# Windowed attention plus top-two expert feed-forward on normalised tokens, with residual

A Trainium2 kernel in Tile, and a series of changes to it. Each change is traced through the code, then its result is given.

The kernel normalises eight sequences of 512 tokens, keeps the normalised rows in `row_all` and turns them into `xnT` for the matmuls. Attention runs as one generator per batch: four projection stages, then five stages for each of four 128-token windows, with two generators taken in turn by `in_turn`. Routing picks two experts per token, `send` scatters the rows into `xg` by expert, and `experts` walks 71 slots of 128 rows, loading weights and adding scaled results into `out` by accumulating DMA. The eight PSUM banks are split over `ps_s` (four), `ps_h` (two), `ps_m` and `ps_t` (one each). PE instructions keep their written order under `manual_schedule`, while tracked tile accesses, slot releases and the manual edges in `measure`, `add`, `send` and `fetch` order the rest.

## The inputs

The reference program's inputs, by name, type and shape:

~~~text
L0_attn_x: float32 [8, 512, 256]
L0_attn_w_qkv: float32 [256, 768]
L0_attn_b_qkv: float32 [768]
L0_attn_w_out: float32 [256, 256]
L0_attn_b_out: float32 [256]
L0_ffn_w12: float32 [8, 1024, 256]
L0_ffn_w3: float32 [8, 256, 512]
L0_ffn_gate_w: float32 [8, 256]
~~~

## The kernel

This version passes the check below.

~~~python
from contextlib import ExitStack
import concourse.bass as bass
import concourse.tile as tile
from concourse import mybir
from concourse.masks import make_identity
from concourse._compat import with_exitstack
F32 = mybir.dt.float32
I32 = mybir.dt.int32
AF = mybir.ActivationFunctionType
ALU = mybir.AluOpType
AX = mybir.AxisListType
PSUM = bass.MemoryType.PSUM
DRAM = bass.MemoryType.DRAM
PE = mybir.EngineType.PE
SP = mybir.EngineType.SP
P = 128
B, L, C = 8, 512, 256
HEADS, D = 16, 16
W, STRIDE = 128, 64
NWIN = L // W
LQ = (NWIN - 1) * STRIDE + W
E, FF = 8, 512
KC = C // P
FC = FF // P
NT = L // P
HP = 32
NJ = P // HP
NG = HEADS // NJ
ND = NG // 2
VW = 18
NPAIR = HEADS // 2
VBUFS = 2
EPS = 1e-5
MASKED = -1e38
TT = B * NT
SLOTS = 2 * TT + E - 1
W3AT = KC * 2 * FF
EW = W3AT + FC * C
ROW = C + 4
GROUPS = ((0, 2), (2, 5), (5, 8))
TG = 3 * NT
SCAN = 8
REGION = B * L + P
SPARE = E * REGION
BEYOND = 1e6
FIRST, SECOND = (-(-(2 * b * L - E * (P - 1)) // P) for _, b in GROUPS[:2])
EARLY = 8
LEAD = 2
TILE_US = 5.5
REST = 1
@with_exitstack
def tile_attn_moe_block(
    ctx: ExitStack,
    tc: tile.TileContext,
    x: bass.AP,
    w_qk: bass.AP,
    b_qk: bass.AP,
    w_v: bass.AP,
    b_v: bass.AP,
    w_out: bass.AP,
    b_out: bass.AP,
    w12t: bass.AP,
    w3t: bass.AP,
    gate_wt: bass.AP,
    out: bass.AP,
):
    nc = tc.nc
    const = ctx.enter_context(tc.tile_pool(name="const", bufs=1))
    res = ctx.enter_context(tc.tile_pool(name="res", bufs=1))
    small = ctx.enter_context(tc.tile_pool(name="small", bufs=2))
    k5 = ctx.enter_context(tc.tile_pool(name="k5", bufs=4))
    we = ctx.enter_context(tc.tile_pool(name="we", bufs=3))
    k2 = ctx.enter_context(tc.tile_pool(name="k2", bufs=12))
    k1 = ctx.enter_context(tc.tile_pool(name="k1", bufs=12))
    ps_s = ctx.enter_context(tc.tile_pool(name="ps_s", bufs=4, space=PSUM))
    ps_h = ctx.enter_context(tc.tile_pool(name="ps_h", bufs=2, space=PSUM))
    ps_m = ctx.enter_context(tc.tile_pool(name="ps_m", bufs=1, space=PSUM))
    ps_t = ctx.enter_context(tc.tile_pool(name="ps_t", bufs=1, space=PSUM))
    dram = ctx.enter_context(tc.tile_pool(name="dram", bufs=1, space=DRAM))
    xg = dram.tile([SPARE + P, ROW], F32, name="xg")
    sums = out.rearrange("b l c -> (b l) c")
    row_all = res.tile([P, TT, ROW], F32, name="row_all")
    xnT = [res.tile([P, KC, L], F32, tag=f"xnT{b}", name=f"xnT{b}") for b in range(B)]
    def load(b, t0, t1):
        nc.sync.dma_start(
            out=row_all[:, b * NT + t0 : b * NT + t1, :C],
            in_=x[b, t0 * P : t1 * P].rearrange("(t p) c -> p t c", p=P),
        )
    for b in range(2):
        for t in range(0, NT, 2):
            load(b, t, t + 2)
    wqk_in = we.tile([P, EW], F32, tag="we", name="wqk_in")[:, : KC * 2 * NG * P]
    nc.sync.dma_start(
        out=wqk_in.rearrange("p (k m) -> p k m", k=KC),
        in_=w_qk.rearrange("(k p) s g m -> p k (s g m)", p=P),
    )
    for b in range(2, B):
        load(b, 0, NT)
    wv_in = k5.tile([P, KC, HEADS, VW], F32, tag="k5", name="wv_in")
    nc.sync.dma_start(
        out=wv_in.rearrange("p k h d -> p k (h d)"),
        in_=w_v.rearrange("(k p) m -> p k m", p=P),
    )
    eps = const.tile([P, 1], F32, name="eps")
    nc.gpsimd.memset(eps, EPS)
    gw = const.tile([P, KC, P], F32, name="gw")
    nc.gpsimd.memset(gw, 0.0)
    nc.scalar.dma_start(
        out=gw[:, :, :E], in_=gate_wt.rearrange("(k p) e -> p k e", p=P)
    )
    bqk = const.tile([P, 2 * NG], F32, name="bqk")
    nc.scalar.dma_start(out=bqk, in_=b_qk)
    bv_in = k5.tile([P, HEADS * VW], F32, tag="k5", name="bv_in")
    nc.sync.dma_start(out=bv_in, in_=b_v.partition_broadcast(P))
    wo = const.tile([P, KC, C], F32, name="wo")
    for c in range(NG):
        nc.sync.dma_start(
            out=wo[c * HP : (c + 1) * HP],
            in_=w_out.rearrange("(c k r) m -> c r k m", c=NG, k=KC)[c],
        )
    bo = const.tile([P, C], F32, name="bo")
    nc.sync.dma_start(out=bo, in_=b_out.partition_broadcast(P))
    added = [
        nc.sync.dma_start(
            out=sums.rearrange("(p r) c -> p (r c)", p=P),
            in_=x.rearrange("b (q r) c -> (b q) (r c)", q=P // B),
        )
    ]
    ident = const.tile([P, P], F32, name="ident")
    make_identity(nc, ident)
    nc.gpsimd.iota(
        row_all[:, :, C : C + 1].bitcast(I32),
        pattern=[[P, TT], [0, 1]],
        base=0,
        channel_multiplier=1,
    )
    order = const.tile([P, E], F32, name="order")
    for e in range(E):
        nc.gpsimd.memset(order[:, e : e + 1], float(e - E))
    region = const.tile([P, E], F32, name="region")
    for e in range(E):
        nc.gpsimd.memset(region[:, e : e + 1], float(e * REGION))
    afteri = const.tile([P, E], I32, name="afteri")
    nc.gpsimd.iota(afteri, pattern=[[REGION, E]], base=0, channel_multiplier=1)
    after = const.tile([P, E], F32, name="after")
    nc.gpsimd.tensor_copy(after, afteri)
    ones = const.tile([P, P], F32, name="ones")
    nc.gpsimd.memset(ones, 1.0)
    earlier = const.tile([P, P], F32, name="earlier")
    nc.gpsimd.affine_select(
        out=earlier,
        in_=ones,
        compare_op=ALU.is_gt,
        fill=0.0,
        base=0,
        pattern=[[1, P]],
        channel_multiplier=-1,
    )
    none = const.tile([P, E, ROW], F32, name="none")
    nc.vector.memset(none, 0.0)
    nc.gpsimd.iota(
        none[:, 0, C : C + 1].bitcast(I32), pattern=[[0, 1]], base=0, channel_multiplier=1
    )
    nc.scalar.dma_start(out=xg[SPARE:], in_=none[:, 0, :])
    pairi = const.tile([P, 2], I32, name="pairi")
    nc.gpsimd.iota(pairi, pattern=[[P, 2]], base=0, channel_multiplier=1)
    pair = const.tile([P, 2], F32, name="pair")
    nc.gpsimd.tensor_copy(pair, pairi)
    placei = k2.tile([P, P], I32, tag="k2", name="placei")
    nc.gpsimd.iota(placei, pattern=[[1, P]], base=1, channel_multiplier=0)
    places = const.tile([P, P], F32, name="places")
    nc.gpsimd.tensor_copy(places, placei)
    counti = const.tile([P, SLOTS], I32, name="counti")
    nc.gpsimd.iota(counti, pattern=[[1, SLOTS]], base=0, channel_multiplier=0)
    count = const.tile([P, SLOTS], F32, name="count")
    nc.gpsimd.tensor_copy(count, counti)
    scan = []
    for i in range(2):
        t = const.tile([P, SCAN + 1 + TG, E], F32, tag=f"scan{i}", name=f"scan{i}")
        nc.gpsimd.memset(t[:, : SCAN + 1, :], 0.0)
        scan.append(t)
    tiles = []
    shift = const.tile([P, E], F32, name="shift")
    nc.gpsimd.memset(shift, BEYOND)
    for i in range(2):
        t = const.tile([P, E + E], F32, tag=f"tiles{i}", name=f"tiles{i}")
        nc.gpsimd.memset(t[:, :E], 0.0)
        tiles.append(t)
    mpads = []
    for i in range(2):
        mpad = const.tile([P, NG, P], F32, tag=f"mpad{i}", name=f"mpad{i}")
        nc.gpsimd.memset(mpad, 0.0)
        mpads.append(mpad)
    vs = []
    for i in range(VBUFS):
        v = const.tile([P, NPAIR, 2 * HP], F32, tag=f"v{i}", name=f"v{i}")
        nc.gpsimd.memset(v, 0.0)
        vs.append(v)
    wqk = const.tile([P, KC, 2, ND, P], F32, name="wqk")
    wide = wqk_in.rearrange("p (k a g j r) -> p k a g j r", k=KC, a=2, g=NG, j=NJ)
    for k in range(KC):
        for a in range(2):
            for d in range(ND):
                nc.gpsimd.tensor_copy(
                    wqk[:, k, a, d, :].rearrange("p (j s r) -> p s j r", j=NJ, s=2),
                    wide[:, k, a, 2 * d : 2 * d + 2, :, :D],
                )
    own = const.tile([P, 2], F32, name="own")
    halves = ident.rearrange("p (j s r) -> p j s r", j=NJ, s=2)
    swap = k2.tile([P, NJ, 2, D], F32, tag="k2", name="swap")
    for i in range(2):
        nc.vector.tensor_reduce(own[:, i : i + 1], halves[:, :, i, :], AX.XY, ALU.add)
        nc.vector.tensor_copy(swap[:, :, i, :], halves[:, :, 1 - i, :])
    own_q = const.tile([P, 2], F32, name="own_q")
    nc.vector.tensor_scalar(own_q, own, D**-0.5, None, ALU.mult)
    bqk_s = const.tile([P, 2 * NG], F32, name="bqk_s")
    swapped = ps_m.tile([P, 512], F32, tag="m", name="swapped")
    nc.tensor.matmul(
        swapped[:, : 2 * NG],
        swap.rearrange("p j s r -> p (j s r)"),
        bqk,
        start=True,
        stop=True,
    )
    nc.vector.tensor_copy(bqk_s, swapped[:, : 2 * NG])
    bq = const.tile([P, 2, NG], F32, name="bq")
    for i, b_ in enumerate((bqk, bqk_s)):
        nc.vector.tensor_scalar(bq[:, i, :], b_[:, :NG], D**-0.5, None, ALU.mult)
    wv = const.tile([P, KC, HEADS, D], F32, name="wv")
    nc.gpsimd.tensor_copy(wv, wv_in[:, :, :, :D])
    bv = small.tile([P, KC, NG, 2 * D], F32, tag="bv", name="bv", bufs=1)
    bv_heads = bv_in.rearrange("p (c k s d) -> p k c s d", c=NG, k=KC, s=2)
    for k in range(KC):
        nc.gpsimd.tensor_copy(
            bv[:, k].rearrange("p c (s d) -> p c s d", s=2), bv_heads[:, k, :, :, :D]
        )
    sides = ps_t.tile([P, 2, C], F32, tag="t", name="sides")
    def pass_bias():
        pb = ps_h.tile([P, 512], F32, tag="h", name="pb")
        for k in range(KC):
            nc.tensor.transpose(
                pb[:, k * P : (k + 1) * P], bv[:, k].rearrange("p c d -> p (c d)"), ident
            )
        bvs = small.tile([P, KC * P], F32, tag="bvs", name="bvs", bufs=1)
        nc.scalar.copy(bvs, pb[:, : KC * P])
        pb = ps_h.tile([P, 512], F32, tag="h", name="pb")
        for k in range(KC):
            nc.tensor.matmul(
                pb[:, :C],
                bvs[:, k * P : (k + 1) * P],
                wo[:, k, :],
                start=(k == 0),
                stop=(k == KC - 1),
            )
        nc.vector.tensor_tensor(bo, pb[:, :C], bo, ALU.add)
    norms = []
    def measure(b, behind=None):
        xn = row_all[:, b * NT : (b + 1) * NT, :C]
        mv = small.tile([P, NT, 2], F32, tag="mv", name="mv")
        for t in range(NT):
            st = small.tile([P, 6], F32, tag="st", name="st")
            stats = nc.vector.bn_stats(st, xn[:, t, :])
            if behind is not None:
                in_order(stats, behind)
            nc.vector.bn_aggr(mv[:, t, :], st)
        rstd = const.tile([P, NT], F32, tag=f"rstd{b}", name=f"rstd{b}")
        nc.scalar.activation(rstd, mv[:, :, 1], AF.Sqrt, bias=eps)
        nc.vector.reciprocal(rstd, rstd)
        off = const.tile([P, NT], F32, tag=f"off{b}", name=f"off{b}")
        nc.vector.scalar_tensor_tensor(
            off, mv[:, :, 0], -1.0, rstd, ALU.mult, ALU.mult
        )
        norms.append((rstd, off))
    def turn_tokens(b):
        xn = row_all[:, b * NT : (b + 1) * NT, :C]
        rstd, off = norms[b]
        for t in range(NT):
            if t % 2:
                nc.scalar.activation(
                    xn[:, t, :],
                    xn[:, t, :],
                    AF.Identity,
                    bias=off[:, t : t + 1],
                    scale=rstd[:, t : t + 1],
                )
            else:
                nc.vector.tensor_scalar(
                    xn[:, t, :],
                    xn[:, t, :],
                    rstd[:, t : t + 1],
                    off[:, t : t + 1],
                    ALU.mult,
                    ALU.add,
                )
        for k in range(KC):
            pt = ps_s.tile([P, L], F32, tag="s", name="pt")
            for t in range(NT):
                nc.tensor.transpose(
                    pt[:, t * P : (t + 1) * P], xn[:, t, k * P : (k + 1) * P], ident
                )
            if k % 2:
                nc.vector.tensor_copy(xnT[b][:, k, :], pt)
            else:
                nc.scalar.copy(xnT[b][:, k, :], pt)
    def gate(b):
        scores = ps_s.tile([P, NT, P], F32, tag="s", name="scores")
        for t in range(NT):
            for k in range(KC):
                nc.tensor.matmul(
                    scores[:, t, :],
                    xnT[b][:, k, t * P : (t + 1) * P],
                    gw[:, k, :],
                    start=(k == 0),
                    stop=(k == KC - 1),
                )
        return scores[:, :, :E]
    def desk(t, name):
        return small.tile([P, TG + 1, E], F32, tag=name, name=name)[:, :t, :]
    def row(t, name, dtype=F32):
        return small.tile([P, TG], dtype, tag=name, name=name)[:, :t]
    def over_e(t):
        return t.unsqueeze(2).to_broadcast([P, t.shape[-1], E])
    def part(n, name):
        return (
            const.tile([P, n], I32, name=f"expert_{name}"),
            const.tile([P, n], I32, name=f"begin_{name}"),
            const.tile([P, n], F32, name=f"less_{name}"),
        )
    ends = (FIRST, SECOND, SLOTS)
    parts = [
        part(n - m, f"part{j}") for j, (m, n) in enumerate(zip((0,) + ends[:-1], ends))
    ]
    def group_of(i):
        return sum(i >= end for end in ends[:-1])
    def entry(i):
        j = group_of(i)
        return parts[j], i - (0, FIRST, SECOND)[j]
    def choose(group, scores):
        t0, t = group[0] * NT, (group[1] - group[0]) * NT
        order_b = order.unsqueeze(1).to_broadcast([P, t, E])
        s, hit, one1, rest, one2, both = (
            desk(t, n) for n in ("s", "hit", "one1", "rest", "one2", "both")
        )
        m1, m2, first = row(t, "m1"), row(t, "m2"), row(t, "first")
        rows = row_all[:, t0 : t0 + t, :]
        def first_best(sc, m, one, first):
            nc.vector.tensor_tensor(hit, sc, over_e(m), ALU.is_ge)
            nc.vector.tensor_tensor(hit, hit, order_b, ALU.mult)
            nc.vector.tensor_reduce(first, hit, AX.X, ALU.min)
            nc.vector.tensor_tensor(one, order_b, over_e(first), ALU.is_equal)
        for i, part in enumerate(scores):
            nc.vector.tensor_copy(s[:, i * NT : (i + 1) * NT, :], part)
        nc.vector.tensor_reduce(m1, s, AX.X, ALU.max)
        first_best(s, m1, one1, rows[:, :, C + 1])
        nc.vector.scalar_tensor_tensor(rest, one1, MASKED, s, ALU.mult, ALU.add)
        nc.vector.tensor_reduce(m2, rest, AX.X, ALU.max)
        nc.vector.tensor_tensor(m1, m1, m2, ALU.subtract)
        nc.scalar.activation(rows[:, :, C + 2], m1, AF.Tanh, scale=0.5)
        nc.vector.tensor_scalar(
            rows[:, :, C + 3], rows[:, :, C + 2], -0.5, 0.5, ALU.mult, ALU.add
        )
        first_best(rest, m2, one2, first)
        nc.vector.tensor_tensor(both, one1, one2, ALU.add)
        nc.vector.tensor_copy(scan[0][:, SCAN + 1 : SCAN + 1 + t, :], both)
        step, a = 1, 0
        while step <= t:
            nc.vector.tensor_tensor(
                scan[1 - a][:, SCAN : SCAN + 1 + t, :],
                scan[a][:, SCAN : SCAN + 1 + t, :],
                scan[a][:, SCAN - step : SCAN + 1 + t - step, :],
                ALU.add,
            )
            step, a = 2 * step, 1 - a
        before = desk(t + 1, "before")
        nc.vector.tensor_copy(before, scan[a][:, SCAN : SCAN + 1 + t, :])
        ranked = nc.vector.tensor_copy(scan[0][:, SCAN, :], before[:, t, :])
        return ranked, t0, t, one1, one2, both, before
    idle = const.tile([P, 2, E], F32, name="idle")
    def note_idle(both, rank):
        others = small.tile([P, 2, E], F32, tag="others", name="others", bufs=1)
        nc.vector.tensor_scalar(others, both[:, :2, :], -1.0, 1.0, ALU.mult, ALU.add)
        nc.vector.scalar_tensor_tensor(
            idle,
            rank[:, : 2 * E].rearrange("p (t e) -> p t e", e=E),
            -1.0,
            pair.unsqueeze(2).to_broadcast([P, 2, E]),
            ALU.mult,
            ALU.add,
        )
        nc.vector.scalar_tensor_tensor(idle, idle, 1.0, others, ALU.add, ALU.mult)
    def idle_tokens(total):
        inverse = small.tile([P, E], F32, tag="inverse", name="inverse", bufs=1)
        for e0 in range(0, E, NG):
            token = bank("token").rearrange("p (e q) -> p e q", q=P)
            for e in range(e0, e0 + NG):
                if e % 2 == 0:
                    at = k2.tile([P, 2, 2, P], F32, tag="k2", name="at")
                    nc.vector.tensor_tensor(
                        at,
                        places.unsqueeze(1).unsqueeze(1).to_broadcast([P, 2, 2, P]),
                        idle[:, :, e : e + 2]
                        .rearrange("p t e -> p e t")
                        .unsqueeze(3)
                        .to_broadcast([P, 2, 2, P]),
                        ALU.is_equal,
                    )
                for t in range(2):
                    nc.tensor.matmul(
                        token[:, e - e0, :],
                        at[:, e % 2, t, :],
                        pair[:, t : t + 1].to_broadcast([P, P]),
                        start=(t == 0),
                        stop=(t == 1),
                    )
            nc.vector.tensor_copy(inverse[:, e0 : e0 + NG], token[:, :, 0])
        some, few = (
            small.tile([P, E], F32, tag=n, name=n, bufs=1) for n in ("some", "few")
        )
        nc.vector.tensor_scalar(some, inverse, pair[:, :1], None, ALU.subtract)
        nc.vector.tensor_scalar(few, total, float(P), None, ALU.is_lt)
        nc.vector.tensor_tensor(some, some, few, ALU.mult)
        nc.vector.tensor_scalar(
            none[:, :, C].bitcast(I32), some, pair[:, :1], None, ALU.add
        )
    def place(t0, t, one1, one2, both, before):
        pr = bank("rank")[:, : t * E]
        nc.tensor.matmul(
            pr,
            ones,
            before[:, :t, :].rearrange("p t e -> p (t e)"),
            start=True,
            stop=False,
        )
        nc.tensor.matmul(
            pr, earlier, both.rearrange("p t e -> p (t e)"), start=False, stop=True
        )
        slot = desk(t, "slot")
        nc.vector.tensor_tensor(
            slot,
            pr.rearrange("p (t e) -> p t e", e=E),
            region.unsqueeze(1).to_broadcast([P, t, E]),
            ALU.add,
        )
        found = []
        for i, one in enumerate((one1, one2)):
            at, ix = row(t, "at"), row(t, f"ix{i}", I32)
            nc.vector.tensor_tensor(one, one, slot, ALU.mult)
            nc.vector.tensor_reduce(at, one, AX.X, ALU.add)
            nc.vector.tensor_copy(ix, at)
            found.append(ix)
        if t0 == 0:
            note_idle(both, pr)
        return t0, t, found
    def running(held):
        nc.vector.tensor_copy(tiles[0][:, E:], held)
        step, i = 1, 0
        while step < E:
            nc.vector.tensor_tensor(
                tiles[1 - i][:, E:],
                tiles[i][:, E:],
                tiles[i][:, E - step : 2 * E - step],
                ALU.add,
            )
            step, i = 2 * step, 1 - i
        return tiles[i][:, E:]
    def table(n, part, held, taken):
        expert, begin, less = part
        nc.vector.tensor_scalar(
            shift[:, : E - 1], held[:, : E - 1], float(-P), float(REGION), ALU.mult, ALU.add
        )
        if taken is not None:
            skip = small.tile([P, E], F32, tag="skip", name="skip", bufs=1)
            nc.vector.tensor_tensor(
                skip[:, : E - 1], taken[:, 1:], taken[:, : E - 1], ALU.subtract
            )
            nc.vector.scalar_tensor_tensor(
                shift[:, : E - 1],
                skip[:, : E - 1],
                float(P),
                shift[:, : E - 1],
                ALU.mult,
                ALU.add,
            )
        upto = running(held)
        past = small.tile([P, SLOTS, E], F32, tag="past", name="past", bufs=1)[:, :n, :]
        nc.vector.tensor_tensor(
            past,
            count[:, :n].unsqueeze(2).to_broadcast([P, n, E]),
            upto.unsqueeze(1).to_broadcast([P, n, E]),
            ALU.is_ge,
        )
        nc.vector.tensor_reduce(less, past[:, :, : E - 1], AX.X, ALU.add)
        nc.vector.tensor_copy(expert, less)
        nc.vector.tensor_scalar(less, less, float(-E), None, ALU.add)
        nc.vector.tensor_tensor(
            past, past, shift.unsqueeze(1).to_broadcast([P, n, E]), ALU.mult
        )
        to = small.tile([P, SLOTS], F32, tag="to", name="to", bufs=1)[:, :n]
        nc.vector.tensor_reduce(to, past, AX.X, ALU.add)
        nc.vector.scalar_tensor_tensor(to, count[:, :n], float(P), to, ALU.mult, ALU.add)
        if taken is not None:
            begun = small.tile([P, 1], F32, tag="begun", name="begun", bufs=1)
            nc.vector.tensor_scalar(begun, taken[:, :1], float(P), None, ALU.mult)
            nc.vector.tensor_scalar(to, to, begun, None, ALU.add)
        nc.vector.tensor_scalar(begin, to, float(SPARE), None, ALU.min)
    used = const.tile([P, 1 + E], F32, name="used")
    nc.gpsimd.memset(used, 0.0)
    wholes = [const.tile([P, E], F32, tag=f"whole{j}", name=f"whole{j}") for j in range(2)]
    def totals(before, t):
        total = bank("total")[:, :E]
        nc.tensor.matmul(total, ones, before[:, t, :], start=True, stop=True)
        return total
    def fill(total, most, off):
        full = small.tile([P, E, TT], F32, tag="full", name="full", bufs=1)[:, :, :most]
        rows = small.tile([P, E], F32, tag="rows", name="rows", bufs=1)
        nc.vector.tensor_scalar(rows, total, off, None, ALU.add)
        nc.vector.scalar_tensor_tensor(
            full,
            count[:, :most].unsqueeze(1).to_broadcast([P, E, most]),
            float(P),
            rows.unsqueeze(2).to_broadcast([P, E, most]),
            ALU.mult,
            ALU.is_lt,
        )
        held = small.tile([P, E], F32, tag="held", name="held", bufs=1)
        nc.vector.tensor_reduce(held, full, AX.X, ALU.add)
        return held
    def full_tiles(j, before, t):
        taken = wholes[j - 1] if j else None
        held = fill(totals(before, t), GROUPS[j][1] * NT, float(1 - P))
        if j:
            nc.vector.tensor_tensor(held, held, taken, ALU.subtract)
        n = ends[j] - (ends[j - 1] if j else 0)
        table(n, parts[j], held, taken)
        nc.vector.tensor_scalar(used[:, 1:], running(held), float(n), None, ALU.min)
        nc.vector.tensor_tensor(wholes[j], used[:, 1:], used[:, :E], ALU.subtract)
        if j:
            nc.vector.tensor_tensor(wholes[j], wholes[j], taken, ALU.add)
    def other_tiles(before, t):
        total = totals(before, t)
        beyond = small.tile([P, E], F32, tag="beyond", name="beyond", bufs=1)
        beyond_i = small.tile([P, E], I32, tag="beyond_i", name="beyond_i", bufs=1)
        nc.vector.tensor_tensor(beyond, total, after, ALU.add)
        nc.vector.tensor_copy(beyond_i, beyond)
        rows = small.tile([P, E], F32, tag="all_rows", name="all_rows", bufs=1)
        nc.vector.tensor_copy(rows, total)
        idle_tokens(rows)
        total = rows
        held = fill(total, TT, 0.0)
        nc.vector.tensor_tensor(held, held, wholes[1], ALU.subtract)
        table(SLOTS - SECOND, parts[2], held, wholes[1])
        return beyond_i
    def in_order(ins, other):
        tc.add_manual_dep(
            ins.ins,
            other.ins.name,
            mybir.DependencyInfo(
                mybir.DependencyClass.NoSync, mybir.DependencyReason.SCHED_ONLY
            ),
            reason="order of issue",
        )
    def add(dma):
        tc.add_manual_dep(
            dma.ins,
            added[-1].ins.name,
            mybir.DependencyInfo(
                mybir.DependencyClass.Sync, mybir.DependencyReason.DATA
            ),
            reason="sums in the same rows",
        )
        if last is not None and sent:
            in_order(dma, sent[-1])
        added.append(dma)
    sent, counts, last = [], [], None
    def send(rows, ix):
        i = nc.gpsimd.indirect_dma_start(
            out=xg,
            out_offset=bass.IndirectOffsetOnAxis(ap=ix, axis=0),
            in_=rows,
            in_offset=None,
        )
        if sent:
            tc.declare_no_dep(i.ins, group="sent", reason="no two rows go to one place")
        tc.add_to_no_dep_group("sent", i.ins)
        for j in range(len(counts)):
            tc.declare_no_dep(i.ins, group=f"full{j}", reason="no row of these tiles")
            tc.add_to_no_dep_group(f"full{j}", i.ins)
        if last is not None:
            in_order(i, added[-1])
            tc.add_manual_dep(
                i.ins,
                last.ins.name,
                mybir.DependencyInfo(
                    mybir.DependencyClass.Sync, mybir.DependencyReason.DATA
                ),
                reason="few at a time",
            )
        sent.append(i)
    def rows_of(t0, t, found):
        return [
            (row_all[:, t0 + i, :], ix[:, i : i + 1]) for i in range(t) for ix in found
        ]
    unused = const.tile([P, W], F32, name="unused")
    banks = [(ps_m, "m"), (ps_h, "h"), (ps_h, "h")]
    def bank(name):
        banks.append(banks.pop(0))
        pool, tag = banks[-1]
        return pool.tile([P, 512], F32, tag=tag, name=name)
    def attention(b):
        qT = k5.tile([P, NG, LQ], F32, tag="k5", name=f"qT{b}")
        kT = k5.tile([P, NG, LQ], F32, tag="k5", name=f"kT{b}")
        for d in range(ND):
            for side, dst in ((0, qT), (1, kT)):
                pq = bank("pq")
                for k in range(KC):
                    nc.tensor.matmul(
                        pq[:, :LQ],
                        wqk[:, k, side, d, :],
                        xnT[b][:, k, :LQ],
                        start=(k == 0),
                        stop=(k == KC - 1),
                    )
                for i, b_ in enumerate((bqk, bqk_s)):
                    g = 2 * d + i
                    bias = b_[:, side * NG + g : side * NG + g + 1]
                    if side == 0 and len(banks) > 1:
                        nc.scalar.activation(
                            dst[:, g, :],
                            pq[:, :LQ],
                            AF.Identity,
                            bias=bq[:, i, g : g + 1],
                            scale=own_q[:, i : i + 1],
                        )
                    elif side == 0:
                        nc.vector.tensor_scalar(
                            dst[:, g, :],
                            pq[:, :LQ],
                            bias,
                            own_q[:, i : i + 1],
                            ALU.add,
                            ALU.mult,
                        )
                    else:
                        nc.scalar.activation(
                            dst[:, g, :],
                            pq[:, :LQ],
                            AF.Identity,
                            bias=bias,
                            scale=own[:, i : i + 1],
                        )
                yield
        for n in range(NWIN):
            yield from window(b, n, qT, kT)
        add(
            nc.gpsimd.dma_start(
                out=out[b].rearrange("(t p) c -> p t c", p=P),
                in_=row_all[:, b * NT : (b + 1) * NT, :C],
                accum_op=ALU.add,
            )
        )
    def window(b, n, qT, kT):
        w0 = n * STRIDE
        pv = bank("pval")
        for k in range(KC):
            nc.tensor.matmul(
                pv[:, :C],
                xnT[b][:, k, w0 : w0 + W],
                wv[:, k].rearrange("p h d -> p (h d)"),
                start=(k == 0),
                stop=(k == KC - 1),
            )
        v = vs[b % VBUFS]
        nc.scalar.copy(
            v.rearrange("p a (u d) -> p a u d", d=D)[:, :, ::3, :],
            pv[:, :C].rearrange("p (a u d) -> p a u d", a=NPAIR, d=D),
        )
        mpad = mpads[b % 2]
        scs = [ps_s.tile([P, NG, W], F32, tag="s", name=f"sc{j}") for j in range(NJ)]
        for g in range(NG):
            for j in range(NJ):
                rows = slice(j * HP, (j + 1) * HP)
                nc.tensor.matmul(
                    scs[j][:, g, :],
                    qT[rows, g, w0 : w0 + W],
                    kT[rows, g, w0 : w0 + W],
                    start=True,
                    stop=True,
                )
        for j in range(NJ):
            at = j * HP + D
            nc.vector.tensor_reduce(
                mpad.rearrange("p (d s) c -> p d (s c)", s=2)[:, :, at : at + P - D + 1 : P - D],
                scs[j].rearrange("p (d s) k -> p d s k", s=2),
                AX.X,
                ALU.max,
                negate=True,
            )
        total = small.tile([P, KC, NG, 2], F32, tag="total", name="total")
        def sums_of(j):
            k, side = divmod(j, 2)
            for g in range(NG):
                at = j * HP + (1 - g % 2) * D
                nc.scalar.activation(
                    unused,
                    scs[j][:, g, :],
                    AF.Exp,
                    bias=mpad[:, g, at : at + 1],
                    accum_out=total[:, k, g, side : side + 1],
                )
        for j in range(NJ // 2):
            sums_of(j)
        yield
        pm = bank("pm")
        for g in range(NG):
            nc.tensor.transpose(pm[:, g * P : (g + 1) * P], mpad[:, g, :], ident)
        qa = k2.tile([P, NG, W], F32, tag="k2", name="qa")
        nc.vector.tensor_tensor(
            qa, pm.rearrange("p (g q) -> p g q", g=NG), qT[:, :, w0 : w0 + W], ALU.add
        )
        for j in range(NJ // 2, NJ):
            sums_of(j)
        nc.vector.reciprocal(total, total)
        share = k1.tile([P, KC, NG * 2, D], F32, tag="k1", name="share")
        nc.vector.tensor_copy(
            share.rearrange("p k a d -> p (k a) d"),
            total.rearrange("p k g s -> p (k g s)").unsqueeze(2).to_broadcast([P, HEADS, D]),
        )
        yield
        sts = [ps_s.tile([P, NG, W], F32, tag="s", name=f"scT{j}") for j in range(NJ)]
        for g in range(NG):
            for j in range(NJ):
                rows = slice(j * HP, (j + 1) * HP)
                nc.tensor.matmul(
                    sts[j][:, g, :],
                    kT[rows, g, w0 : w0 + W],
                    qa[rows, g, :],
                    start=True,
                    stop=True,
                )
        prs = []
        for j in range(NJ):
            pr = k2.tile([P, NG, W], F32, tag="k2", name="pr")
            nc.scalar.activation(pr, sts[j], AF.Exp)
            prs.append(pr)
        turned = bank("shares")[:, :C]
        for k in range(KC):
            nc.tensor.transpose(
                turned[:, k * P : (k + 1) * P],
                share[:, k].rearrange("p a d -> p (a d)"),
                ident,
            )
        shares = k1.tile([P, KC, W], F32, tag="k1", name="shares")
        nc.scalar.copy(shares.rearrange("p k q -> p (k q)"), turned)
        yield
        po = bank("po").rearrange("p (k q) -> p k q", q=W)[:, :KC, :]
        for j in range(NJ):
            k, side = divmod(j, 2)
            for g in range(NG):
                nc.tensor.matmul(
                    po[g * HP : (g + 1) * HP, k, :],
                    v[:, g * KC + k, side * HP : (side + 1) * HP],
                    prs[j][:, g, :],
                    start=(j == 0),
                    stop=(j == NJ - 1),
                    skip_group_check=True,
                )
        oT = k1.tile([P, KC, W], F32, tag="k1", name="oT")
        nc.vector.tensor_tensor(oT, po, shares, ALU.mult)
        yield
        pp = bank("pp")
        for k in range(KC):
            nc.tensor.matmul(
                pp[:, :C], oT[:, k, :], wo[:, k, :], start=(k == 0), stop=(k == KC - 1)
            )
        nc.vector.tensor_tensor(row_all[:, b * NT + n, :C], pp[:, :C], bo, ALU.add)
        yield
    def in_turn(gens):
        gens = list(gens)
        live = [gens.pop(0), gens.pop(0)]
        rounds = 0
        while live:
            for g in list(live):
                if rounds in range(2 * ND, 2 * ND + LEAD) and g is live[1]:
                    continue
                if next(g, live) is live:
                    live.remove(g)
                    if gens:
                        live.append(gens.pop(0))
                else:
                    yield
            rounds += 1
    def fetch(i):
        g = k1.tile([P, ROW], F32, tag="k1", name="xgt")
        (_, begin, _), k = entry(i)
        at = nc.values_load(
            begin[0:1, k : k + 1],
            engines=(SP,),
            min_val=0,
            max_val=SPARE,
            skip_runtime_bounds_check_because="SPARE at most",
        )
        dma = nc.sync.dma_start(out=g, in_=xg[bass.ds(at, P), :])
        j = group_of(i)
        if j < len(ends) - 1:
            tc.declare_no_dep(
                dma.ins, group=f"full{j}", reason="no row of these tiles is among those sent later"
            )
            tc.add_to_no_dep_group(f"full{j}", dma.ins)
        assert len(counts) > j
        for s in sent[: counts[j]]:
            tc.add_manual_dep(
                dma.ins,
                s.ins.name,
                mybir.DependencyInfo(
                    mybir.DependencyClass.Sync, mybir.DependencyReason.DATA
                ),
                reason="rows of any tile may come with any of these",
            )
        return g
    def turn(g):
        for k in range(KC):
            nc.tensor.transpose(
                sides[:, 0, k * P : (k + 1) * P], g[:, k * P : (k + 1) * P], ident
            )
        gT = k1.tile([P, KC, P], F32, tag="k1", name="xgT")
        nc.scalar.copy(gT.rearrange("p k t -> p (k t)"), sides[:, 0])
        return gT
    def weights(i):
        (expert, _, _), k = entry(i)
        e = nc.values_load(
            expert[0:1, k : k + 1],
            engines=(SP,),
            min_val=0,
            max_val=E - 1,
            skip_runtime_bounds_check_because="a count of at most E - 1",
        )
        w = we.tile([P, EW], F32, tag="we", name="we")
        nc.sync.dma_start(
            out=w[:, :W3AT].rearrange("p (k h) -> p k h", k=KC),
            in_=w12t[bass.ds(e, 1)].rearrange("o (k p) h -> p (o k) h", p=P),
        )
        nc.sync.dma_start(
            out=w[:, W3AT:].rearrange("p (k c) -> p k c", k=FC),
            in_=w3t[bass.ds(e, 1)].rearrange("o (k p) c -> p (o k) c", p=P),
        )
        return w
    def hidden(gT, w, half):
        nonlocal last
        p = ps_h.tile([P, FC, P], F32, tag="h", name=f"h{half + 1}")
        for f in range(FC):
            for k in range(KC):
                at = k * 2 * FF + half * FF + f * P
                product = nc.tensor.matmul(
                    p[:, f, :],
                    w[:, at : at + P],
                    gT[:, k, :],
                    start=(k == 0),
                    stop=(k == KC - 1),
                )
        last = product
        return p.rearrange("p f t -> p (f t)")
    def gated(ph):
        s = k2.tile([P, FF], F32, tag="k2", name="tanh")
        nc.scalar.activation(s, ph[0], AF.Tanh, scale=0.5)
        nc.vector.scalar_tensor_tensor(s, s, 1.0, ph[0], ALU.add, ALU.mult)
        hid = k2.tile([P, FF], F32, tag="k2", name="hid")
        nc.vector.tensor_tensor(hid, ph[1], s, ALU.mult)
        return hid
    def project(i, g, hid, w):
        py = sides[:, 1]
        for f in range(FC):
            nc.tensor.matmul(
                py,
                hid[:, f * P : (f + 1) * P],
                w[:, W3AT + f * C : W3AT + (f + 1) * C],
                start=(f == 0),
                stop=(f == FC - 1),
            )
        (_, _, less), k = entry(i)
        wt = small.tile([P, 2], F32, tag="wt", name="wt")
        nc.vector.scalar_tensor_tensor(
            wt[:, 0:1],
            g[:, C + 1 : C + 2],
            less[:, k : k + 1],
            g[:, C + 2 : C + 3],
            ALU.is_equal,
            ALU.mult,
        )
        nc.vector.tensor_scalar(
            wt[:, 1:2], wt[:, 0:1], g[:, C + 3 : C + 4], 0.5, ALU.add, ALU.mult
        )
        y = k1.tile([P, C], F32, tag="k1", name="y")
        nc.vector.tensor_scalar(y, py, wt[:, 1:2], None, ALU.mult)
        add(
            nc.gpsimd.indirect_dma_start(
                out=sums,
                out_offset=bass.IndirectOffsetOnAxis(
                    ap=g[:, C : C + 1].bitcast(I32), axis=0
                ),
                in_=y,
                in_offset=None,
                compute_op=ALU.add,
            )
        )
    def experts():
        ws = [weights(0), weights(1)]
        got = [fetch(0), fetch(1)]
        turned = turn(got[0])
        before = None
        for i in range(SLOTS):
            if i + 2 in ends[:-1]:
                send_all(1 + ends.index(i + 2))
            if i + 2 < SLOTS:
                got.append(fetch(i + 2))
            ph = [hidden(turned, ws[i], 0)]
            yield 1.8
            if i + 1 < SLOTS:
                following = turn(got[i + 1])
            if i + 1 == SLOTS:
                project(*before)
            ph.append(hidden(turned, ws[i], 1))
            hid = gated(ph)
            yield 2.0
            if before is not None and i + 1 < SLOTS:
                project(*before)
            if i + 2 < SLOTS:
                ws.append(weights(i + 2))
            yield 1.7
            before = (i, got[i], hid, ws[i])
            turned = following
        project(*before)
    with tc.manual_schedule(engines={PE}):
        stages = in_turn(attention(b) for b in range(B))
        n_stages = B * (2 * ND + 5 * NWIN)
        done = 0
        def stage(n):
            nonlocal done
            for _ in range(n):
                next(stages)
                done += 1
        (b0, b1), (b2, b3), (b4, b5) = GROUPS
        for b in range(b1):
            measure(b)
        for b in range(b1):
            turn_tokens(b)
        ranked, *chosen = choose(GROUPS[0], [gate(b) for b in range(b1)])
        stage(EARLY)
        for r in rows_of(*place(*chosen)):
            send(*r)
        counts.append(len(sent))
        for b in range(b2, b3):
            measure(b, ranked if b > b2 else None)
            if b == b2:
                full_tiles(0, chosen[-1], chosen[1])
        scores = []
        for b in range(b2, b3):
            turn_tokens(b)
            scores.append(gate(b))
        pass_bias()
        _, *chosen = choose(GROUPS[1], scores)
        waiting = rows_of(*place(*chosen))
        banks[:] = [(ps_m, "m")]
        def others():
            nonlocal chosen
            measure(b4)
            yield
            full_tiles(1, chosen[-1], chosen[1])
            yield
            scores = []
            for b in range(b4, b5):
                turn_tokens(b)
                if b + 1 < b5:
                    measure(b + 1)
                yield
                scores.append(gate(b))
                yield
            _, *chosen = choose(GROUPS[2], scores)
            for _ in range(5):
                yield
            later = rows_of(*place(*chosen))
            yield
            yield
            beyond = other_tiles(chosen[-1], chosen[1])
            later.extend((none[:, e, :], beyond[:, e : e + 1]) for e in range(E))
            send_all(1)
            waiting.extend(later)
            yield
        steps = others()
        def send_all(j):
            if j == 2:
                for _ in steps:
                    pass
            while waiting and len(counts) <= j:
                send(*waiting.pop(0))
            if len(counts) <= j:
                counts.append(len(sent))
        due, at, sends = 0.0, 0.0, 0.0
        for us in experts():
            at += us
            due += us * (n_stages - EARLY) / ((SLOTS - REST) * TILE_US)
            while due >= 1.0 and done < n_stages:
                stage(1)
                due -= 1.0
            next(steps, None)
            if len(counts) == 1:
                sends += us * (counts[0] * 3 / 2) / ((FIRST - 2) * TILE_US)
            else:
                sends += us * (counts[0] * 2) / ((SECOND - FIRST - 2) * TILE_US)
            while sends >= 1.0 and waiting:
                send(*waiting.pop(0))
                sends -= 1.0
            sends = min(sends, 1.0)
            if done == n_stages:
                next(stages, None)
def kernel(
    L0_attn_x,
    L0_attn_w_qkv,
    L0_attn_b_qkv,
    L0_attn_w_out,
    L0_attn_b_out,
    L0_ffn_w12,
    L0_ffn_w3,
    L0_ffn_gate_w,
):
    import numpy as np
    import concourse.bacc as bacc
    from concourse.bass_utils import run_bass_kernel_spmd
    w_qkv = np.asarray(L0_attn_w_qkv).reshape(C, 3, HEADS, D)
    b_qkv = np.asarray(L0_attn_b_qkv).reshape(3, HEADS, D)
    f32 = np.float32
    w_qk = np.zeros((C, 2, HEADS, HP), f32)
    w_qk[..., :D] = w_qkv[:, :2]
    b_qk = np.zeros((2, HEADS, HP), f32)
    b_qk[..., :D] = b_qkv[:2]
    b_qk[1, :, D] = 1.0
    w_v = np.zeros((C, HEADS, VW), f32)
    w_v[..., :D] = w_qkv[:, 2]
    b_v = np.zeros((HEADS, VW), f32)
    b_v[..., :D] = b_qkv[2]
    b_v[:, D] = 1.0
    ins = {
        "x": np.asarray(L0_attn_x),
        "w_qk": w_qk.reshape(C, 2, NG, P),
        "b_qk": b_qk.reshape(2 * NG, P).T,
        "w_v": w_v.reshape(C, HEADS * VW),
        "b_v": b_v.reshape(HEADS * VW),
        "w_out": np.asarray(L0_attn_w_out),
        "b_out": np.asarray(L0_attn_b_out),
        "w12t": np.asarray(L0_ffn_w12).transpose(0, 2, 1),
        "w3t": np.asarray(L0_ffn_w3).transpose(0, 2, 1),
        "gate_wt": np.asarray(L0_ffn_gate_w).T,
    }
    nc = bacc.Bacc("TRN2", target_bir_lowering=False, num_devices=1)
    arrays, args = {}, []
    for name, a in ins.items():
        a = np.ascontiguousarray(a)
        arrays[f"in_{name}"] = a
        args.append(
            nc.dram_tensor(
                f"in_{name}", a.shape, mybir.dt.from_np(a.dtype), kind="ExternalInput"
            ).ap()
        )
    args.append(nc.dram_tensor("out_0", (B, L, C), F32, kind="ExternalOutput").ap())
    with tile.TileContext(nc) as tc:
        tile_attn_moe_block(tc, *args)
    r = run_bass_kernel_spmd(nc, [arrays], core_ids=[0])
    return r.results[0]["out_0"]
~~~

## The check

Each version is built for the chip and then run in the instruction-level simulator with its race detector on. The run must end, and the outputs must be finite and agree with the reference within bounds. A version can fail by a data race (a PSUM bank conflict among them), a semaphore race, a deadlock, NaN or inf, wrong values, a read of memory that it has not written, or a refusal by the build. The simulator fills memory that was never written with NaN and refuses most reads of bytes that still belong to an earlier tile. Tile gives a tile its slot at its first write; tiles of one tag take their slots in the order in which the code first writes them, while other ready work may be reordered; a deadlock over slots is found when the kernel is built.

## Change 1, to the kernel above

~~~diff
--- before.py
+++ after.py
@@ -45,7 +45,6 @@
 BEYOND = 1e6
 FIRST, SECOND = (-(-(2 * b * L - E * (P - 1)) // P) for _, b in GROUPS[:2])
 EARLY = 8
-LEAD = 2
 TILE_US = 5.5
 REST = 1
 @with_exitstack
@@ -752,7 +751,7 @@
         shares = k1.tile([P, KC, W], F32, tag="k1", name="shares")
         nc.scalar.copy(shares.rearrange("p k q -> p (k q)"), turned)
         yield
-        po = bank("po").rearrange("p (k q) -> p k q", q=W)[:, :KC, :]
+        po = ps_s.tile([P, NG, W], F32, tag="s", name="po")[:, :KC, :]
         for j in range(NJ):
             k, side = divmod(j, 2)
             for g in range(NG):
@@ -775,20 +774,15 @@
         nc.vector.tensor_tensor(row_all[:, b * NT + n, :C], pp[:, :C], bo, ALU.add)
         yield
     def in_turn(gens):
-        gens = list(gens)
-        live = [gens.pop(0), gens.pop(0)]
-        rounds = 0
-        while live:
+        live, gens = [], list(gens)
+        while gens or live:
+            while gens and len(live) < 2:
+                live.append(gens.pop(0))
             for g in list(live):
-                if rounds in range(2 * ND, 2 * ND + LEAD) and g is live[1]:
-                    continue
                 if next(g, live) is live:
                     live.remove(g)
-                    if gens:
-                        live.append(gens.pop(0))
                 else:
                     yield
-            rounds += 1
     def fetch(i):
         g = k1.tile([P, ROW], F32, tag="k1", name="xgt")
         (_, begin, _), k = entry(i)
@@ -959,7 +953,7 @@
         pass_bias()
         _, *chosen = choose(GROUPS[1], scores)
         waiting = rows_of(*place(*chosen))
-        banks[:] = [(ps_m, "m")]
+        del banks[1:]
         def others():
             nonlocal chosen
             measure(b4)
~~~

The change moves `po` from `bank` to a `ps_s` tile of tag "s", removes the `LEAD` offset from `in_turn`, and replaces the assignment to `banks` with `del banks[1:]`. Two things are to be checked: whether the bank left in `banks` can serve attention alongside `hidden`'s tiles, and whether one batch's `sums_of` calls can release its `scs` slots before the other batch's `scs` matmuls need them.

Eight `pq` tiles, two `rank` tiles and one `total` tile make eleven `bank` calls before `del banks[1:]`. Eleven rotations of three entries leave `(ps_h, "h")` in front. `h1` keeps one of its two slots across `yield 1.8`; each attention tile from `bank` is read out in the stage that fills it, so the other slot circulates. That place holds.

Both batches now enter their first window stage in one round. Batch 0 fills `sc0` to `sc3`, all four "s" slots, and of its four `sums_of` calls writes only `sums_of(0)` and `sums_of(1)` before its `yield`, which free two. Batch 1 opens `sc0` and `sc1` there. Its third matmul, g = 0 and j = 2, needs a slot of batch 0's `sc2` or `sc3`.

Batch 0's `sums_of(2)` is written a stage later and overwrites the single `unused` tile after batch 1's `sums_of(0)` and `sums_of(1)`. Those need reductions over all four g, whose matmuls stand behind the third one on PE under `manual_schedule`. The circle is closed, and every expert matmul behind it stops too.

Verdict: it deadlocks.

Result: the version deadlocked.

~~~text
DeadlockException: Deadlock detected!
Tile wt_1347 (needed by I-1348, InstTensorScalarPtr from kernel.py::875) is waiting for a slot of tag 'wt' (without tag= or offset=, a tile's tag is its name) of pool 'small' (bufs=2); all of that tag's slots are held by wt_1049, wt_1230.
Tile we_1060 (needed by I-1061, InstDMACopy from kernel.py::832) is waiting for a slot of tag 'we' (without tag= or offset=, a tile's tag is its name) of pool 'we' (bufs=3); all of that tag's slots are held by we_695, we_701, we_851.
Tile sc2_860 (needed by I-864, InstMatmult from kernel.py::681) is waiting for a slot of tag 's' of pool 'ps_s' (bufs=4); all of that tag's slots are held by sc0_858, sc1_859, sc2_777, sc3_778.
If the tiles on a line above must be live at the same time, raise bufs= for their tag or give some of them another tag.
[cut]
~~~

## Change 2, to the kernel above

~~~diff
--- before.py
+++ after.py
@@ -45,7 +45,6 @@
 BEYOND = 1e6
 FIRST, SECOND = (-(-(2 * b * L - E * (P - 1)) // P) for _, b in GROUPS[:2])
 EARLY = 8
-LEAD = 2
 TILE_US = 5.5
 REST = 1
 @with_exitstack
@@ -196,6 +195,10 @@
         v = const.tile([P, NPAIR, 2 * HP], F32, tag=f"v{i}", name=f"v{i}")
         nc.gpsimd.memset(v, 0.0)
         vs.append(v)
+    half = const.tile([P, 2 * HP], F32, name="half")
+    nc.gpsimd.memset(half, 0.0)
+    nc.gpsimd.memset(half[:, :D], 1.0)
+    nc.gpsimd.memset(half[:, HP + D :], 1.0)
     wqk = const.tile([P, KC, 2, ND, P], F32, name="wqk")
     wide = wqk_in.rearrange("p (k a g j r) -> p k a g j r", k=KC, a=2, g=NG, j=NJ)
     for k in range(KC):
@@ -600,7 +603,6 @@
         return [
             (row_all[:, t0 + i, :], ix[:, i : i + 1]) for i in range(t) for ix in found
         ]
-    unused = const.tile([P, W], F32, name="unused")
     banks = [(ps_m, "m"), (ps_h, "h"), (ps_h, "h")]
     def bank(name):
         banks.append(banks.pop(0))
@@ -695,20 +697,6 @@
                 ALU.max,
                 negate=True,
             )
-        total = small.tile([P, KC, NG, 2], F32, tag="total", name="total")
-        def sums_of(j):
-            k, side = divmod(j, 2)
-            for g in range(NG):
-                at = j * HP + (1 - g % 2) * D
-                nc.scalar.activation(
-                    unused,
-                    scs[j][:, g, :],
-                    AF.Exp,
-                    bias=mpad[:, g, at : at + 1],
-                    accum_out=total[:, k, g, side : side + 1],
-                )
-        for j in range(NJ // 2):
-            sums_of(j)
         yield
         pm = bank("pm")
         for g in range(NG):
@@ -716,14 +704,6 @@
         qa = k2.tile([P, NG, W], F32, tag="k2", name="qa")
         nc.vector.tensor_tensor(
             qa, pm.rearrange("p (g q) -> p g q", g=NG), qT[:, :, w0 : w0 + W], ALU.add
-        )
-        for j in range(NJ // 2, NJ):
-            sums_of(j)
-        nc.vector.reciprocal(total, total)
-        share = k1.tile([P, KC, NG * 2, D], F32, tag="k1", name="share")
-        nc.vector.tensor_copy(
-            share.rearrange("p k a d -> p (k a) d"),
-            total.rearrange("p k g s -> p (k g s)").unsqueeze(2).to_broadcast([P, HEADS, D]),
         )
         yield
         sts = [ps_s.tile([P, NG, W], F32, tag="s", name=f"scT{j}") for j in range(NJ)]
@@ -742,30 +722,24 @@
             pr = k2.tile([P, NG, W], F32, tag="k2", name="pr")
             nc.scalar.activation(pr, sts[j], AF.Exp)
             prs.append(pr)
-        turned = bank("shares")[:, :C]
-        for k in range(KC):
-            nc.tensor.transpose(
-                turned[:, k * P : (k + 1) * P],
-                share[:, k].rearrange("p a d -> p (a d)"),
-                ident,
-            )
-        shares = k1.tile([P, KC, W], F32, tag="k1", name="shares")
-        nc.scalar.copy(shares.rearrange("p k q -> p (k q)"), turned)
         yield
-        po = bank("po").rearrange("p (k q) -> p k q", q=W)[:, :KC, :]
+        po = ps_s.tile([P, 2, KC, W], F32, tag="s", name="po")
         for j in range(NJ):
             k, side = divmod(j, 2)
-            for g in range(NG):
-                nc.tensor.matmul(
-                    po[g * HP : (g + 1) * HP, k, :],
-                    v[:, g * KC + k, side * HP : (side + 1) * HP],
-                    prs[j][:, g, :],
-                    start=(j == 0),
-                    stop=(j == NJ - 1),
-                    skip_group_check=True,
-                )
+            half_ = slice(side * HP, (side + 1) * HP)
+            for i, of in enumerate((lambda g: v[:, g * KC + k, half_], lambda g: half[:, half_])):
+                for g in range(NG):
+                    nc.tensor.matmul(
+                        po[g * HP : (g + 1) * HP, i, k, :],
+                        of(g),
+                        prs[j][:, g, :],
+                        start=(j == 0 and i == 0),
+                        stop=(j == NJ - 1 and i == 1),
+                        skip_group_check=True,
+                    )
         oT = k1.tile([P, KC, W], F32, tag="k1", name="oT")
-        nc.vector.tensor_tensor(oT, po, shares, ALU.mult)
+        nc.vector.reciprocal(oT, po[:, 1])
+        nc.vector.tensor_tensor(oT, po[:, 0], oT, ALU.mult)
         yield
         pp = bank("pp")
         for k in range(KC):
@@ -775,20 +749,15 @@
         nc.vector.tensor_tensor(row_all[:, b * NT + n, :C], pp[:, :C], bo, ALU.add)
         yield
     def in_turn(gens):
-        gens = list(gens)
-        live = [gens.pop(0), gens.pop(0)]
-        rounds = 0
-        while live:
+        live, gens = [], list(gens)
+        while gens or live:
+            while gens and len(live) < 2:
+                live.append(gens.pop(0))
             for g in list(live):
-                if rounds in range(2 * ND, 2 * ND + LEAD) and g is live[1]:
-                    continue
                 if next(g, live) is live:
                     live.remove(g)
-                    if gens:
-                        live.append(gens.pop(0))
                 else:
                     yield
-            rounds += 1
     def fetch(i):
         g = k1.tile([P, ROW], F32, tag="k1", name="xgt")
         (_, begin, _), k = entry(i)
~~~

The change computes softmax sums by matmuls against a new `half` tile into a wider `po` in `ps_s`, dropping `sums_of` and `shares`, and removes the `LEAD` offset from `in_turn`. Two things are to be checked: whether the start flags make every region of `po` overwrite once and then accumulate, and whether `scs`, `sts` and `po` of two batches in step can share the four "s" slots.

`po` has 2 × 2 × 128 float32 columns, one 2 KiB bank, and g selects a quadrant. In each quadrant only j = 0, i = 0 carries `start`, and it comes first on PE. The Trainium skill, page "PSUM — Partial Sum Buffer", states that such a matmul clears the written bits of the whole bank in its quadrant, and that later matmuls overwrite where the bit is clear. So j = 0, i = 1 and both i of j = 2 overwrite, while j = 1 and j = 3 accumulate. `half` has ones in columns 0–15 and 48–63, the columns `v` fills, so every sum meets its numerator's row.

Both batches write four `scs` tiles in one round. Their only readers are the `tensor_reduce` calls of the same stage, which need no later matmul, so batch 0's slots come free for batch 1. `sts` is released by the Exps into `pr`: eight `pr`, two `hid` and one `tanh` fit twelve `k2` slots. `po` is released by `reciprocal` and the multiply of its own stage.

Verdict: it passes the check.

Result: the version passed the check.

## Change 3, on top of change 2

~~~diff
--- before.py
+++ after.py
@@ -589,7 +589,8 @@
             tc.declare_no_dep(i.ins, group=f"full{j}", reason="no row of these tiles")
             tc.add_to_no_dep_group(f"full{j}", i.ins)
         if last is not None:
-            in_order(i, added[-1])
+            if len(added) > 1:
+                in_order(i, added[-1])
             tc.add_manual_dep(
                 i.ins,
                 last.ins.name,
@@ -608,6 +609,9 @@
         banks.append(banks.pop(0))
         pool, tag = banks[-1]
         return pool.tile([P, 512], F32, tag=tag, name=name)
+    def product(*args, **kwargs):
+        nonlocal last
+        last = nc.tensor.matmul(*args, **kwargs)
     def attention(b):
         qT = k5.tile([P, NG, LQ], F32, tag="k5", name=f"qT{b}")
         kT = k5.tile([P, NG, LQ], F32, tag="k5", name=f"kT{b}")
@@ -928,7 +932,7 @@
         pass_bias()
         _, *chosen = choose(GROUPS[1], scores)
         waiting = rows_of(*place(*chosen))
-        banks[:] = [(ps_m, "m")]
+        del banks[1:]
         def others():
             nonlocal chosen
             measure(b4)
~~~

The change makes `send` skip its `in_order` edge while `added` holds only the initial copy, defines an uncalled helper `product`, and trims `banks` with `del banks[1:]`. Two things are to be checked: whether the pool left in `banks` can serve both attention and `hidden` without a circular wait for slots, and whether sends before the first `add` need no issue order against the initial copy.

Eleven `bank` calls precede `del banks[1:]`: eight `pq`, two `rank` and one `total`. The rotation then has `(ps_h, "h")` in front, so these tiles share two slots with `hidden`. Between `h1` and `h2`, `h1` holds one slot and the `bank` tiles take the other in turn; each one's readers are written before the next `bank` tile and need no later matmul. `gated` stands directly after `h2`. Its `tanh` and `hid`, beside eight `pr` and the previous `hid`, make eleven of twelve `k2` slots, so both "h" slots come free without a circle.

`added[0]` is the `nc.sync` copy of `x` into `out`. A send reads `row_all` or `none` and an index tile and writes `xg`, so it shares no written byte with that copy. The skipped edge was `NoSync`, an order of issue only, and the `Sync` edge to `last` stays. The first `add` still takes a `Sync` edge to `added[-1]`, the copy. In `hidden`, `product` is a local name, so the helper alters nothing.

Verdict: it passes the check.

Result: the version passed the check.

## Change 4, on top of change 3

~~~diff
--- before.py
+++ after.py
@@ -45,6 +45,7 @@
 BEYOND = 1e6
 FIRST, SECOND = (-(-(2 * b * L - E * (P - 1)) // P) for _, b in GROUPS[:2])
 EARLY = 8
+WITH_ROW = 1.6
 TILE_US = 5.5
 REST = 1
 @with_exitstack
@@ -619,7 +620,7 @@
             for side, dst in ((0, qT), (1, kT)):
                 pq = bank("pq")
                 for k in range(KC):
-                    nc.tensor.matmul(
+                    product(
                         pq[:, :LQ],
                         wqk[:, k, side, d, :],
                         xnT[b][:, k, :LQ],
@@ -668,7 +669,7 @@
         w0 = n * STRIDE
         pv = bank("pval")
         for k in range(KC):
-            nc.tensor.matmul(
+            product(
                 pv[:, :C],
                 xnT[b][:, k, w0 : w0 + W],
                 wv[:, k].rearrange("p h d -> p (h d)"),
@@ -685,7 +686,7 @@
         for g in range(NG):
             for j in range(NJ):
                 rows = slice(j * HP, (j + 1) * HP)
-                nc.tensor.matmul(
+                product(
                     scs[j][:, g, :],
                     qT[rows, g, w0 : w0 + W],
                     kT[rows, g, w0 : w0 + W],
@@ -714,7 +715,7 @@
         for g in range(NG):
             for j in range(NJ):
                 rows = slice(j * HP, (j + 1) * HP)
-                nc.tensor.matmul(
+                product(
                     sts[j][:, g, :],
                     kT[rows, g, w0 : w0 + W],
                     qa[rows, g, :],
@@ -733,7 +734,7 @@
             half_ = slice(side * HP, (side + 1) * HP)
             for i, of in enumerate((lambda g: v[:, g * KC + k, half_], lambda g: half[:, half_])):
                 for g in range(NG):
-                    nc.tensor.matmul(
+                    product(
                         po[g * HP : (g + 1) * HP, i, k, :],
                         of(g),
                         prs[j][:, g, :],
@@ -747,7 +748,7 @@
         yield
         pp = bank("pp")
         for k in range(KC):
-            nc.tensor.matmul(
+            product(
                 pp[:, :C], oT[:, k, :], wo[:, k, :], start=(k == 0), stop=(k == KC - 1)
             )
         nc.vector.tensor_tensor(row_all[:, b * NT + n, :C], pp[:, :C], bo, ALU.add)
@@ -818,19 +819,17 @@
         )
         return w
     def hidden(gT, w, half):
-        nonlocal last
         p = ps_h.tile([P, FC, P], F32, tag="h", name=f"h{half + 1}")
         for f in range(FC):
             for k in range(KC):
                 at = k * 2 * FF + half * FF + f * P
-                product = nc.tensor.matmul(
+                product(
                     p[:, f, :],
                     w[:, at : at + P],
                     gT[:, k, :],
                     start=(k == 0),
                     stop=(k == KC - 1),
                 )
-        last = product
         return p.rearrange("p f t -> p (f t)")
     def gated(ph):
         s = k2.tile([P, FF], F32, tag="k2", name="tanh")
@@ -916,51 +915,51 @@
             measure(b)
         for b in range(b1):
             turn_tokens(b)
-        ranked, *chosen = choose(GROUPS[0], [gate(b) for b in range(b1)])
+        _, *chosen = choose(GROUPS[0], [gate(b) for b in range(b1)])
         stage(EARLY)
-        for r in rows_of(*place(*chosen)):
-            send(*r)
+        pass_bias()
+        waiting = rows_of(*place(*chosen))
+        full_tiles(0, chosen[-1], chosen[1])
+        due = 0.0
+        while waiting:
+            due += WITH_ROW
+            send(*waiting.pop(0))
+            stage(int(due))
+            due -= int(due)
         counts.append(len(sent))
-        for b in range(b2, b3):
-            measure(b, ranked if b > b2 else None)
-            if b == b2:
-                full_tiles(0, chosen[-1], chosen[1])
-        scores = []
-        for b in range(b2, b3):
-            turn_tokens(b)
-            scores.append(gate(b))
-        pass_bias()
-        _, *chosen = choose(GROUPS[1], scores)
-        waiting = rows_of(*place(*chosen))
+        early = done
         del banks[1:]
         def others():
-            nonlocal chosen
-            measure(b4)
-            yield
-            full_tiles(1, chosen[-1], chosen[1])
-            yield
-            scores = []
-            for b in range(b4, b5):
-                turn_tokens(b)
-                if b + 1 < b5:
-                    measure(b + 1)
+            for j, (b0, b1) in enumerate(GROUPS[1:], 1):
+                measure(b0)
                 yield
-                scores.append(gate(b))
+                scores, held = [], None
+                for b in range(b0, b1):
+                    turn_tokens(b)
+                    if b + 1 < b1:
+                        measure(b + 1)
+                    yield
+                    scores.append(gate(b))
+                    if j > 1:
+                        yield
+                _, *chosen = choose(GROUPS[j], scores)
+                for _ in range(4):
+                    yield
+                if j > 1:
+                    send_all(j - 1)
+                waiting.extend(rows_of(*place(*chosen)))
                 yield
-            _, *chosen = choose(GROUPS[2], scores)
-            for _ in range(5):
-                yield
-            later = rows_of(*place(*chosen))
-            yield
-            yield
-            beyond = other_tiles(chosen[-1], chosen[1])
-            later.extend((none[:, e, :], beyond[:, e : e + 1]) for e in range(E))
-            send_all(1)
-            waiting.extend(later)
-            yield
+                if j + 1 < len(GROUPS):
+                    full_tiles(j, chosen[-1], chosen[1])
+                    yield
+                else:
+                    yield
+                    beyond = other_tiles(chosen[-1], chosen[1])
+                    waiting.extend((none[:, e, :], beyond[:, e : e + 1]) for e in range(E))
+                    yield
         steps = others()
         def send_all(j):
-            if j == 2:
+            if j == len(GROUPS) - 1:
                 for _ in steps:
                     pass
             while waiting and len(counts) <= j:
@@ -970,15 +969,15 @@
         due, at, sends = 0.0, 0.0, 0.0
         for us in experts():
             at += us
-            due += us * (n_stages - EARLY) / ((SLOTS - REST) * TILE_US)
+            due += us * (n_stages - early) / ((SLOTS - REST) * TILE_US)
             while due >= 1.0 and done < n_stages:
                 stage(1)
                 due -= 1.0
             next(steps, None)
             if len(counts) == 1:
-                sends += us * (counts[0] * 3 / 2) / ((FIRST - 2) * TILE_US)
+                sends += us * (counts[0] * 3 / 2) / ((FIRST - 5.5) * TILE_US)
             else:
-                sends += us * (counts[0] * 2) / ((SECOND - FIRST - 2) * TILE_US)
+                sends += us * (counts[0] * 2) / ((SECOND - FIRST - 6) * TILE_US)
             while sends >= 1.0 and waiting:
                 send(*waiting.pop(0))
                 sends -= 1.0
~~~

The change makes attention matmuls update `last`, interleaves the first group's sends with attention stages at `WITH_ROW`, and moves the second group's routing into `others`. Two things are to be checked: whether `others` extends `waiting` with the second group's rows and fills `parts[1]` before `experts` calls `send_all(1)`, and whether each `row_all` tile is sent before `window` overwrites it.

`next(steps, None)` runs once at each of the three yields of an expert slot. For j = 1, `others` measures in step 1, turns and gates batches 2–4 in steps 2–5, and calls `choose` in step 5. Step 9 extends `waiting` and step 10 calls `full_tiles`. `experts` calls `send_all(1)` when i + 2 = 9, after 7 × 3 = 21 steps, so that place holds.

`rows_of` lists the first group tile by tile, two sends each, so `row_all[:, 4, :]`, batch 1's first tile, goes out in sends 9 and 10. The eight early stages are all `pq`. The batches then alternate through five window stages, so batch 0 writes tile 0 in stage 17 and batch 1 writes tile 4 in stage 18.

At `WITH_ROW` = 1.6, seven sends bring eleven more stages, up to stage 19. Sends 9 and 10 thus follow the write of `row_all[:, b * NT + n, :C]` and read it. The experts receive attention output in place of normalised tokens for batch 1's first 128 positions, which come out wrong.

Verdict: it gives wrong values.

Result: the version gave wrong values.

~~~text
output 0 (8, 512, 256): relative error 6.698e-02 (under 2e-2 is asked for); farthest at (1, 60, 7): -0.05983348935842514 for -2.2503771781921387
~~~

## Change 5, to the kernel above

~~~diff
--- before.py
+++ after.py
@@ -775,20 +775,15 @@
         nc.vector.tensor_tensor(row_all[:, b * NT + n, :C], pp[:, :C], bo, ALU.add)
         yield
     def in_turn(gens):
-        gens = list(gens)
-        live = [gens.pop(0), gens.pop(0)]
-        rounds = 0
-        while live:
+        live, gens = [], list(gens)
+        while gens or live:
+            while gens and len(live) < 2:
+                live.append(gens.pop(0))
             for g in list(live):
-                if rounds in range(2 * ND, 2 * ND + LEAD) and g is live[1]:
-                    continue
                 if next(g, live) is live:
                     live.remove(g)
-                    if gens:
-                        live.append(gens.pop(0))
                 else:
                     yield
-            rounds += 1
     def fetch(i):
         g = k1.tile([P, ROW], F32, tag="k1", name="xgt")
         (_, begin, _), k = entry(i)
~~~

The change rewrites `in_turn` so that two attention generators advance alternately from the start, without the `LEAD` rounds in which the second was skipped. Two things are to be checked: whether the `scs` slots of one batch can be released by its `sums_of` calls before the other batch's `scs` matmuls need them, and whether the `k2` slots suffice for both batches' `qa` and `pr` beside `tanh` and `hid`.

A first window stage writes four `scs` tiles, the whole of `ps_s`, then `sums_of(0)` and `sums_of(1)`; `sums_of(2)` and `sums_of(3)` follow its `yield`. After the eight `EARLY` stages both batches enter this stage in one round. Batch 1 takes the two slots that batch 0's first sums free. Its matmuls run g outside j, so the third opens `sc2`, while batch 0's `sc2` and `sc3` hold the remaining slots.

Batch 0's `sums_of(2)` writes `unused`, one `const` tile, which batch 1's `sums_of(0)` and `sums_of(1)` write earlier in the code. Those Exps need `mpad` from reductions over g = 0 to 3, so they need matmuls after the third. `manual_schedule` keeps these behind the third on PE. The matmul waits for the slot, the slot for `sums_of(2)`, that for batch 1's Exps, and those for later matmuls.

In `k2`, eight `pr`, two `hid` and one `tanh` make eleven of twelve, with each `qa` freed by its `sts` matmuls. That place holds but is never reached, and expert matmuls behind the block leave `wt` and `we` unreleased.

Verdict: it deadlocks.

Result: the version deadlocked.

~~~text
DeadlockException: Deadlock detected!
Tile wt_1347 (needed by I-1348, InstTensorScalarPtr from kernel.py::876) is waiting for a slot of tag 'wt' (without tag= or offset=, a tile's tag is its name) of pool 'small' (bufs=2); all of that tag's slots are held by wt_1049, wt_1230.
Tile we_1060 (needed by I-1061, InstDMACopy from kernel.py::833) is waiting for a slot of tag 'we' (without tag= or offset=, a tile's tag is its name) of pool 'we' (bufs=3); all of that tag's slots are held by we_695, we_701, we_851.
Tile sc2_860 (needed by I-864, InstMatmult from kernel.py::682) is waiting for a slot of tag 's' of pool 'ps_s' (bufs=4); all of that tag's slots are held by sc0_858, sc1_859, sc2_777, sc3_778.
If the tiles on a line above must be live at the same time, raise bufs= for their tag or give some of them another tag.
[cut]
~~~
